# A change to a kernel

A Trainium2 kernel in raw Bass. Each change is traced through the code before it is run; then its result is given, and at the end why.

## The inputs

From the reference program:

~~~python
kernel_name = 'mk_seq_preln_d1_jaxref_r8_e2c8a8'
~~~

The reference program's inputs, by name, type and shape:

~~~text
L0_attn_x: float32 [8, 256, 128]
L0_attn_Wqkv: float32 [3072, 128]
L0_attn_bqkv: float32 [3072]
L0_attn_Wout: float32 [128, 1024]
L0_attn_bout: float32 [128]
L0_attn_rel_k_emb: float32 [129, 64]
L0_attn_rel_v_emb: float32 [129, 64]
L0_attn_alphas_raw: float32 [3, 16]
L0_ffn_base_w: float32 [128, 128]
L0_ffn_base_b: float32 [128]
L0_ffn_lora_A: float32 [128, 8]
L0_ffn_lora_B: float32 [8, 8, 128]
L0_ffn_router_w: float32 [8, 128]
L0_ffn_router_b: float32 [8]
~~~

## The kernel

This version passes the check below. Parts that the changes do not touch are left out, as marked.

~~~python
import numpy as np
import concourse.bass as bass
from concourse import mybir
from contextlib import ExitStack
def preln_attention_ffn(nc: bass.Bass, x_d, wqkv_d, bqkv_d, wout_d, bout_d, relk_d, relv_d, relvc_d, alphas_d,
                        wffn_d, bffn_d, lorab_d, out_d):
    f32, bf16 = mybir.dt.float32, mybir.dt.bfloat16
    ALU, ACT = mybir.AluOpType, mybir.ActivationFunctionType
    AX = mybir.AxisListType
    B, N, DIM = x_d.shape
    P = 128
    VOCAB, DH = relv_d.shape
    MAXREL = (VOCAB - 1) // 2
    NP = wqkv_d.shape[1] // (3 * P)
    ORDER = alphas_d.shape[1] // NP
    TOPK = 32
    ROUNDS = TOPK // 8
    SCALE = DH ** -0.5
    E_ = 8
    R_ = lorab_d.shape[0] // E_
    SCALING = 16 / R_
    EPS = 1e-5
    T = N // P
    TILES = B * T
    PAIRS = B * NP
    HEADS = 2 * PAIRS
    LOW = -3.0e38
    STEEP = 2.0 ** 64
    WIN = 192
    FILL = MAXREL - 1
    DYN = P + FILL
    ROW = 2 * DYN + P
    LEFT = MAXREL
    AROW = 2 * WIN + 2 * MAXREL
    FFN = DIM + E_ + R_
    DRING = 4
    band_d = [nc.dram_tensor(f"band_scratch{i}", (P, 2 * ROW), f32).ap() for i in range(2)]
    diag_d = [nc.dram_tensor(f"diag_scratch{i}", (P, AROW), f32).ap() for i in range(DRING)]
    ctx = ExitStack()
    with ctx:
        def sb(name, shape, dt=f32):
            return ctx.enter_context(nc.sbuf_tensor(name, shape, dt))
        def sem(name):
            return ctx.enter_context(nc.semaphore(name))
        ident = sb("ident", [P, P])
        ones = sb("ones", [P, P])
# ... lines 47 to 66 left out
        stats = sb("stats", [P, TILES, 6])
        mv = sb("mv", [P, TILES, 2])
        std = sb("std", [P, TILES])
        rstd = sb("rstd", [P, TILES])
        xn = sb("xn", [P, TILES, DIM])
        xnT = sb("xnT", [P, B * N])
# ... lines 73 to 76 left out
        skew = [sb(f"skew{i}", [P, 2, T, WIN]) for i in range(2)]
        s_sb = [sb(f"s_sb{i}", [P, T, N]) for i in range(4)]
        top8 = [sb(f"top8_{i}", [P, T, TOPK]) for i in range(2)]
        work = [sb(f"work{t}", [P, 2, N]) for t in range(T)]
        pen = [sb(f"pen{i}", [P, T, N]) for i in range(2)]
        nmax = [sb(f"nmax{i}", [P, T]) for i in range(2)]
        limit = [sb(f"limit{i}", [P, T]) for i in range(2)]
        rsum = [sb(f"rsum{i}", [P, T]) for i in range(2)]
        rinv = [sb(f"rinv{i}", [P, T]) for i in range(2)]
        a_sb = [sb(f"a_sb{i}", [P, T, N]) for i in range(3)]
        aT = [sb(f"aT{i}", [P, 2, T, N]) for i in range(4)]
        clip = [sb(f"clip{i}", [P, 2, T, MAXREL]) for i in range(2)]
        diag = [sb(f"diag{i}", [P, 2, T, P]) for i in range(2)]
        diagT = [sb(f"diagT{i}", [P, 2, T, P]) for i in range(2)]
        r1T = [sb(f"r1T{i}", [P, N]) for i in range(3)]
        r2T = [sb(f"r2T{i}", [P, N]) for i in range(2)]
        r3T = [sb(f"r3T{i}", [P, N]) for i in range(2)]
        rows = [sb(f"rows{i}", [P, 2, T, P]) for i in range(2)]
        y_sb, yn, ynT, o_sb = x_sb, xn, xnT, xn
        ffn = sb("ffn", [P, TILES, FFN])
        warm = sb("warm", [P, 1])
        shift = sb("shift", [P, TILES])
        lmax = sb("lmax", [P, TILES])
        gate = sb("gate", [P, TILES, E_])
        gsum = sb("gsum", [P, TILES])
        ginv = sb("ginv", [P, TILES])
        gbf = sb("gbf", [P, TILES, E_], bf16)
        z_sb = sb("z_sb", [P, TILES, E_, R_])
        zT = sb("zT", [P, B, P])
        def pb(name):
            return ctx.enter_context(nc.psum_tensor(name, [P, 512], f32))
        ps_qk, ps_p0, ps_p1, ps_s0, ps_s1, ps_a, ps_d, ps_y = (
            pb(n) for n in ("ps_qk", "ps_p0", "ps_p1", "ps_s0", "ps_s1", "ps_a", "ps_d", "ps_y"))
        ps_p, ps_s = [ps_p0, ps_p1], [ps_s0, ps_s1]
        ps_v, ps_r1, ps_r2, ps_r3, ps_rows = ps_qk, ps_d, ps_p1, ps_p0, ps_d
        ps_x = [ps_s0, ps_s1, ps_s0, ps_s1, ps_y]
        ps_f = [ps_s0, ps_s1, ps_s0, ps_s1, ps_s0, ps_s1, ps_s0, ps_p0]
        ps_z = [ps_qk, ps_a, ps_d]
        ps_l = [ps_s0, ps_s1, ps_qk, ps_a, ps_p0, ps_p1]
        x_in = [sem(f"x_in{g}") for g in range(TILES // 4)]
# ... lines 117 to 127 left out
        s_ready, s_saved, s_added = sem("s_ready"), sem("s_saved"), sem("s_added")
        top_step, nmax_done = sem("top_step"), sem("nmax_done")
        limit_done, ramp_done, pen_added = sem("limit_done"), sem("ramp_done"), sem("pen_added")
        exp_done, rinv_done, normed = sem("exp_done"), sem("rinv_done"), sem("normed")
        diag_out = [sem(f"diag_out{i}") for i in range(DRING)]
        diag_in = [sem(f"diag_in{i}") for i in range(DRING)]
# ... lines 134 to 137 left out
        r1_saved, r2_saved, r3_saved = sem("r1_saved"), sem("r2_saved"), sem("r3_saved")
        rows_ready, rows_saved = sem("rows_ready"), sem("rows_saved")
        proj_done, y_done, y_stats = sem("proj_done"), sem("y_done"), sem("y_stats")
        std2_done, yn_done, ynT_ready, ynT_saved = sem("std2_done"), sem("yn_done"), sem("ynT_ready"), sem("ynT_saved")
        f_ready, f_saved = sem("f_ready"), sem("f_saved")
        lmax_done, gate_exp = sem("lmax_done"), sem("gate_exp")
        z_done, zT_ready, zT_saved = sem("z_done"), sem("zT_ready"), sem("zT_saved")
# ... lines 145 to 148 left out
        def on(p):
            return 0 <= p < PAIRS
        def past(p):
            return min(p + 1, PAIRS)
        def reach(eng, semaphore, value):
            if value > 0:
                eng.wait_ge(semaphore, value)
        def ring(eng, semaphores, i):
            if i >= 0:
                eng.wait_ge(semaphores[i % len(semaphores)], 16 * (i // len(semaphores) + 1))
        SLOTS = range(-3, PAIRS + 4)
        MADE = 1 + 1 + 1 + 4 + 1 + 1 + 1
        DONE = TILES - T
        GROUPS = TILES // 4
        @block.sync
        def _(sp):
# ... lines 165 to 182 left out
            def load_wout():
                for dst, src in ((wout[:], wout_d.rearrange("(h p) n -> p h n", p=P)), (bout[:], bout_d.to_broadcast([P, DIM]))):
                    sp.dma_start(dst, src).then_inc(wout_in, 16)
                for i in range(DRING):
                    dst = bass.AP(diag_d[i].tensor, 0, [[AROW, P], [LEFT + 2 * WIN, 2], [1, LEFT]])
                    sp.dma_start(dst, zeros[:, 0:2 * LEFT].rearrange("p (h c) -> p h c", h=2)).then_inc(scratch_zero, 16)
            def load_ffn():
                for dst, src in ((wffn[:], wffn_d), (bffn[:, 0:DIM + E_], bffn_d.to_broadcast([P, DIM + E_])),
                                 (lorab[0:E_ * R_, :], lorab_d), (lorab[E_ * R_:P, :], lorab_d)):
                    sp.dma_start(dst, src).then_inc(ffn_in, 16)
            def send_a(g):
                sp.wait_ge(normed, T * (g + 1))
                if g < DRING:
                    sp.wait_ge(scratch_zero, 16 * (2 + DRING))
                ring(sp, diag_in, g - DRING)
                src = bass.AP(a_sb[g % 3][:].tensor, 0, [[T * N, P], [N + MAXREL, T], [1, WIN]])
                dst = bass.AP(diag_d[g % DRING].tensor, LEFT, [[AROW, P], [WIN, T], [1, WIN]])
                sp.dma_start(dst, src).then_inc(diag_out[g % DRING], 16)
            def fetch_diagonals(g):
                p = g // 2
                ring(sp, diag_out, g)
                reach(sp, g_ready, p - 1)
                src = bass.AP(diag_d[g % DRING].tensor, 0, [[AROW + 1, P], [LEFT + WIN + 1, T], [1, P]])
                sp.dma_start(diag[p % 2][:, g % 2, :, :], src).then_inc(diag_in[g % DRING], 16)
# ... lines 207 to 239 left out
        def _(pool):
            nc.gpsimd.memset(ones[:], 1.0).then_inc(made, 1)
            nc.gpsimd.memset(zeros[:], 0.0).then_inc(made, 1)
            pool.wait_ge(made, 2)
            nc.gpsimd.affine_select(out=ident[:], in_=ones[:], compare_op=ALU.is_equal, fill=0.0, base=0,
                                    pattern=[[-1, P]], channel_multiplier=1).then_inc(made, 1)
            for h in range(2):
                nc.gpsimd.affine_select(out=mask[:, h, 0, :], in_=ones[:, 0:MAXREL], compare_op=ALU.is_ge, fill=0.0,
                                        base=-1, pattern=[[1, MAXREL]], channel_multiplier=-1).then_inc(made, 1)
                nc.gpsimd.affine_select(out=mask[:, h, 1, :], in_=ones[:, 0:MAXREL], compare_op=ALU.is_ge, fill=0.0,
                                        base=-1 - MAXREL, pattern=[[-1, MAXREL]], channel_multiplier=1).then_inc(made, 1)
            pool.wait_ge(made, 7)
            nc.gpsimd.tensor_scalar(mask[:, :, 1, :], mask[:, :, 1, :], -1.0, 1.0, ALU.mult, ALU.mult).then_inc(made, 1)
            nc.gpsimd.memset(bffn[:, DIM + E_:FFN], 0.0).then_inc(made, 1)
            nc.gpsimd.memset(warm[:], 1.0).then_inc(made, 1)
            def add_skew(g):
                p = g // 2
                ring(pool, skew_in, g)
                pool.wait_ge(s_saved, g + 1)
                near = bass.AP(s_sb[g % 4][:].tensor, 0, [[T * N, P], [N + MAXREL, T], [1, WIN]])
                nc.gpsimd.tensor_tensor(near, near, skew[p % 2][:, g % 2, :, :], ALU.add).then_inc(s_added, 1)
            def negative_max(g):
                pool.wait_ge(top_step, 14 * g + 2)
                reach(pool, exp_done, T * (g - 1))
                nc.gpsimd.tensor_scalar(nmax[g % 2][:], top8[g % 2][:, :, 0], -1.0, 1.0, ALU.mult,
                                        ALU.mult).then_inc(nmax_done, 1)
            def scale_limit(g):
                pool.wait_ge(top_step, 14 * (g + 1))
                reach(pool, ramp_done, T * (g - 1))
                nc.gpsimd.tensor_scalar(limit[g % 2][:], top8[g % 2][:, :, TOPK - 1], STEEP, 1.0, ALU.mult,
                                        ALU.mult).then_inc(limit_done, 1)
            def fill_band(p):
                pool.wait_ge(band_saved, 2 * (p + 1))
                edges = bass.AP(band[p % 2][:].tensor, FILL, [[2 * T * DYN, P], [T * DYN, 2], [2 * P - 1, 2], [0, FILL]])
                beyond = bass.AP(band[p % 2][:].tensor, 0, [[2 * T * DYN, P], [T * DYN, 2], [FILL + 2 * P, 2], [1, FILL]])
                nc.gpsimd.tensor_scalar(beyond, edges, 1.0, 1.0, ALU.mult, ALU.mult).then_inc(band_filled, 1)
            def add_penalty(g):
                pool.wait_ge(ramp_done, T * (g + 1))
                nc.gpsimd.tensor_tensor(s_sb[g % 4][:], s_sb[g % 4][:], pen[g % 2][:], ALU.subtract).then_inc(pen_added, 1)
            def normalise(g):
                pool.wait_ge(rinv_done, g + 1)
                for t in range(T):
                    nc.gpsimd.tensor_scalar(a_sb[g % 3][:, t, :], a_sb[g % 3][:, t, :], rinv[g % 2][:, t:t + 1], 1.0,
                                            ALU.mult, ALU.mult).then_inc(normed, 1)
            def clip_block(p):
                pool.wait_ge(t_saved, 2 * p + 2)
                reach(pool, r1_ready, 2 * (p - 1))
                src = bass.AP(aT[p % 4][:].tensor, MAXREL, [[2 * T * N, P], [T * N, 2], [N + MAXREL, T], [1, MAXREL]])
                nc.gpsimd.tensor_tensor(clip[p % 2][:], src, mask[:], ALU.mult).then_inc(clipped, 1)
            def slot(q):
                if on(q - 1):
                    scale_limit(2 * q - 1)
                if on(q - 2):
                    clip_block(q - 2)
                if on(q):
                    negative_max(2 * q)
                if on(q - 1):
                    add_penalty(2 * q - 1)
                if on(q + 2):
                    fill_band(q + 2)
                if on(q):
                    add_skew(2 * q + 1)
                if on(q - 1):
                    normalise(2 * q - 1)
                if on(q):
                    scale_limit(2 * q)
                    negative_max(2 * q + 1)
                    add_penalty(2 * q)
                if on(q + 1):
                    add_skew(2 * q + 2)
                if on(q):
                    normalise(2 * q)
            def scale_wout(i):
                pool.wait_ge(alpha_done, 1)
                pool.wait_ge(wout_in, 16 * 2)
                nc.gpsimd.tensor_tensor(wk[:, i, :, :], wout[:], al[:, :, i:i + 1].to_broadcast([P, NP, DIM]),
                                        ALU.mult).then_inc(wk_done, 1)
            def add_bout(g):
                pool.wait_ge(xn_done, TILES)
                nc.gpsimd.tensor_tensor(x_sb[:, 4 * g:4 * g + 4, :], x_sb[:, 4 * g:4 * g + 4, :],
                                        bout[:].unsqueeze(1).to_broadcast([P, 4, DIM]), ALU.add).then_inc(xb_done, 1)
            def second_normal(a, e):
                for i in range(a, e):
                    nc.gpsimd.tensor_scalar(yn[:, i, :], y_sb[:, i, :], rstd[:, i:i + 1], shift[:, i:i + 1], ALU.mult,
                                            ALU.add).then_inc(yn_done, 1)
            def add_base(i, a, e):
                pool.wait_ge(f_saved, e // T)
                pool.wait_ge(y_done, e // T)
                nc.gpsimd.tensor_tensor(y_sb[:, a:e, :], y_sb[:, a:e, :], ffn[:, a:e, 0:DIM], ALU.add).then_inc(by_done, 1)
            for q in range(-3, PAIRS - 1):
                slot(q)
                if 1 <= q <= ORDER:
                    scale_wout(q - 1)
                if ORDER < q <= ORDER + GROUPS:
                    add_bout(q - ORDER - 1)
            q = PAIRS - 1
            scale_limit(2 * q - 1)
            clip_block(q - 2)
            negative_max(2 * q)
            add_penalty(2 * q - 1)
            add_skew(2 * q + 1)
            normalise(2 * q - 1)
            scale_limit(2 * q)
            negative_max(2 * q + 1)
            add_penalty(2 * q)
            pool.wait_ge(y_stats, 2)
            second_normal(0, 4)
            normalise(2 * q)
            scale_limit(2 * q + 1)
            clip_block(q - 1)
            add_penalty(2 * q + 1)
            second_normal(4, 8)
            normalise(2 * q + 1)
            second_normal(8, DONE)
            clip_block(q)
            for i, (a, e) in enumerate(((0, 4), (4, 8), (8, DONE), (DONE, TILES))):
                add_base(i, a, e)
        @block.scalar
        def _(act):
            for dst, src, semaphore in ((relk[0:DH, :], relk_d, relk_in), (relk[DH:P, :], relk_d, relk_in),
                                        (bqkv[:], bqkv_d.rearrange("p (h c) -> p h c", h=NP), cols_in)):
                act.dma_start(dst, src).then_inc(semaphore, 16)
            act.wait_ge(var_done, 1)
            nc.scalar.activation(std[:, 0:4], mv[:, 0:4, 1], ACT.Sqrt).then_inc(std_done, 1)
            def save_xnT(g):
                act.wait_ge(xnT_ready, g + 1)
                nc.scalar.copy(xnT[:, g * 4 * P:(g + 1) * 4 * P], ps_y[:]).then_inc(xnT_saved, 1)
            def save_aT(g):
                p = g // 2
                act.wait_ge(t_ready, g + 1)
                reach(act, r3_ready, 2 * (p - 3))
                nc.scalar.copy(aT[p % 4][:, g % 2, :, :].rearrange("p c n -> p (c n)"), ps_a[:]).then_inc(t_saved, 1)
            def ramp(g):
                act.wait_ge(limit_done, g + 1)
                reach(act, pen_added, g - 1)
                for t in range(T):
                    nc.scalar.activation(pen[g % 2][:, t, :], s_sb[g % 4][:, t, :], ACT.Relu, bias=limit[g % 2][:, t:t + 1],
                                         scale=-STEEP).then_inc(ramp_done, 1)
            def exponent(g):
                act.wait_ge(pen_added, g + 1)
                act.wait_ge(nmax_done, g + 1)
                reach(act, t_ready, g - 2)
                ring(act, diag_out, g - 3)
                reach(act, rinv_done, g - 1)
                for t in range(T):
                    nc.scalar.activation(a_sb[g % 3][:, t, :], s_sb[g % 4][:, t, :], ACT.Exp, bias=nmax[g % 2][:, t:t + 1],
                                         scale=1.0, accum_out=rsum[g % 2][:, t:t + 1]).then_inc(exp_done, 1)
            def save_queries(p):
# ... lines 388 to 400 left out
            def save_band(p):
                for h in range(2):
                    ring(act, band_out, 2 * p + h - 4)
                    act.wait_ge(p_ready, 2 * p + h + 1)
                    nc.scalar.copy(band[p % 2][:, h, FILL:FILL + 2 * P], ps_p[h][:, 0:2 * P]).then_inc(band_saved, 1)
            def save_scores(p):
                for h in range(2):
                    act.wait_ge(s_ready, 2 * p + h + 1)
                    reach(act, exp_done, T * (2 * p + h - 3))
                    nc.scalar.copy(s_sb[(2 * p + h) % 4][:].rearrange("p t n -> p (t n)"), ps_s[h][:]).then_inc(s_saved, 1)
            def save_diagonals(p):
                act.wait_ge(g_ready, p + 1)
                reach(act, r1_ready, 2 * (p - 1))
                nc.scalar.copy(diagT[p % 2][:].rearrange("p h t n -> p (h t n)"), ps_d[:]).then_inc(g_saved, 1)
            def save_values(p):
                act.wait_ge(v_ready, p + 1)
                reach(act, r1_ready, 2 * (p - 1))
                nc.scalar.copy(v_sb[p % 2][:].rearrange("p t d -> p (t d)"), ps_v[:, 0:N]).then_inc(v_saved, 1)
            def save_first(p):
                hp = p % NP
                act.wait_ge(r1_ready, 2 * p + 2)
                reach(act, proj_done, p - 2)
                for t in range(T):
                    nc.scalar.activation(r1T[p % 3][:, t * P:(t + 1) * P], ps_r1[:, t * P:(t + 1) * P], ACT.Identity,
                                         bias=rcol[:, hp, t:t + 1], scale=1.0).then_inc(r1_saved, 1)
            def save_second(p):
                act.wait_ge(r2_ready, 2 * p + 2)
                reach(act, proj_done, p - 1)
                nc.scalar.copy(r2T[p % 2][:], ps_r2[:, 0:N]).then_inc(r2_saved, 1)
            def save_third(p):
                act.wait_ge(r3_ready, 2 * p + 2)
                reach(act, proj_done, p - 1)
                nc.scalar.copy(r3T[p % 2][:], ps_r3[:, 0:N]).then_inc(r3_saved, 1)
            def save_rows(q):
                i = q - 2
                a, e = (0 if on(q - 2) else 1), (2 if on(q - 3) else 1)
                act.wait_ge(rows_ready, i + 1)
                reach(act, r2_ready, 2 * (i - 1))
                reach(act, r3_ready, 2 * (i - 2))
                nc.scalar.copy(rows[i % 2][:, a:e, :, :].rearrange("p r t d -> p (r t d)"),
                               ps_rows[:, a * N:e * N]).then_inc(rows_saved, 1)
            def slot(q):
# ... lines 443 to 465 left out
                if on(q - 1):
                    save_aT(2 * q - 1)
                    save_values(q - 1)
                if on(q - 2):
                    save_rows(q)
            def root(a, e):
                nc.scalar.activation(std[:, a:e], mv[:, a:e, 1], ACT.Sqrt).then_inc(std2_done, 1)
            def save_ynT(g, a, e):
                act.wait_ge(ynT_ready, g + 1)
                nc.scalar.copy(ynT[:, a * P:e * P], ps_x[g][:, 0:(e - a) * P]).then_inc(ynT_saved, 1)
            def gate_weights(i, a, e):
                act.wait_ge(lmax_done, i + 1)
                nc.scalar.activation(gate[:, a:e, :], gate[:, a:e, :], ACT.Exp).then_inc(gate_exp, 1)
            def save_zT(i, a, e):
                act.wait_ge(zT_ready, i + 1)
                nc.scalar.mul(zT[:, a:e, :].rearrange("p b n -> p (b n)"), ps_z[i][:, 0:(e - a) * P],
                              SCALING).then_inc(zT_saved, 1)
# ... lines 483 to 485 left out
            act.wait_ge(var_done, 2)
            nc.scalar.activation(std[:, 4:TILES], mv[:, 4:TILES, 1], ACT.Sqrt).then_inc(std_done, 1)
            for q in (-2, -1):
                save_band(q + 2)
                if on(q + 1):
                    save_scores(q + 1)
                save_queries(q + 3)
            act.wait_ge(late_in, 16 * 8)
            nc.scalar.activation(al[:], al[:], ACT.Exp, scale=-1.0).then_inc(alpha_exp, 1)
            act.wait_ge(relv_done, 2 * T + 1)
            for q in range(0, PAIRS):
                slot(q)
                if 0 <= q < GROUPS - 1:
                    save_xnT(q + 1)
                if q == PAIRS - 2:
                    act.wait_ge(y_stats, 1)
                    root(0, DONE)
            q = PAIRS
            ramp(2 * q - 1)
            save_aT(2 * q - 2)
            save_diagonals(q - 2)
            save_ynT(0, 0, 4)
            save_ynT(1, 4, 8)
            exponent(2 * q - 1)
            save_second(q - 3)
            save_third(q - 4)
            save_first(q - 2)
            save_ynT(2, 8, 12)
            save_ynT(3, 12, DONE)
            save_values(q - 1)
            save_aT(2 * q - 1)
            save_rows(q)
            save_second(q - 2)
            save_third(q - 3)
            save_diagonals(q - 1)
            save_first(q - 1)
            save_rows(q + 1)
            save_second(q - 1)
            save_third(q - 2)
            gate_weights(0, 0, DONE)
            save_rows(q + 2)
            nc.scalar.activation(warm[:, 0:1], warm[:, 0:1], ACT.Sqrt).then_inc(warmed, 1)
            save_third(q - 1)
            save_zT(0, 0, 4)
            save_zT(1, 4, B - 1)
            act.wait_ge(y_stats, 3)
            root(DONE, TILES)
            act.wait_ge(warmed, 1)
            nc.scalar.activation(warm[:, 0:1], warm[:, 0:1], ACT.Exp).then_inc(warmed, 1)
            save_ynT(4, DONE, TILES)
            gate_weights(1, DONE, TILES)
            save_zT(2, B - 1, B)
        @block.vector
        def _(dve):
            steps = [0]
            def own(ins):
                steps[0] += 1
                ins.then_inc(dve_p, 1)
                dve.wait_ge(dve_p, steps[0])
            def moments(a, e):
                for i in range(a, e):
                    if i % 4 == 0:
                        dve.wait_ge(x_in[i // 4], 16)
                    nc.vector.bn_stats(stats[:, i, :], x_sb[:, i, :]).then_inc(row_stats, 1)
                for i in range(a, e):
                    dve.wait_ge(row_stats, a + i + 1)
                    nc.vector.bn_aggr(mv[:, i, :], stats[:, i, :]).then_inc(row_stats, 1)
                dve.wait_ge(row_stats, 2 * e)
                nc.vector.tensor_scalar(mv[:, a:e, 1], mv[:, a:e, 1], EPS, None, ALU.add).then_inc(var_done, 1)
            def normal_rows(a, e):
                own(nc.vector.reciprocal(rstd[:, a:e], std[:, a:e]))
                for i in range(a, e):
                    nc.vector.tensor_scalar(xn[:, i, :], x_sb[:, i, :], mv[:, i, 0:1], rstd[:, i:i + 1],
                                            ALU.subtract, ALU.mult).then_inc(xn_done, 1)
            moments(0, 4)
            dve.wait_ge(std_done, 1)
            normal_rows(0, 4)
            dve.wait_ge(relk_in, 32)
            own(nc.vector.tensor_scalar(relkt[:, 0, :], relk[:, 0:P], relk[:, P:VOCAB], None, ALU.subtract))
            nc.vector.tensor_scalar(relkt[:, 1, :], relk[:, 1:VOCAB], relk[:, 0:1], None, ALU.subtract).then_inc(relk_done, 1)
            dve.wait_ge(cols_in, 16)
            nc.vector.tensor_scalar(kcol[:], bqkv[:, :, 1], SCALE, None, ALU.mult).then_inc(cols_done, 1)
            moments(4, TILES)
            dve.wait_ge(std_done, 2)
            normal_rows(4, TILES)
            dve.wait_ge(late_in, 16 * 8)
            for t in range(T):
                nc.vector.tensor_scalar(rcol[:, :, t], bqkv[:, :, 2], relvc[:, t:t + 1], None, ALU.add).then_inc(relv_done, 1)
                nc.vector.tensor_tensor(relv[:, t, :], relv[:, t, :], edge[:, t, :], ALU.subtract).then_inc(relv_done, 1)
            nc.vector.tensor_tensor(clipv[:], edge[:, 1, :], edge[:, 0, :], ALU.subtract).then_inc(relv_done, 1)
            STEPS = T * (2 * ROUNDS - 1)
            def divide(g):
                dve.wait_ge(exp_done, T * (g + 1))
                reach(dve, normed, T * (g - 1))
                nc.vector.reciprocal(rinv[g % 2][:], rsum[g % 2][:]).then_inc(rinv_done, 1)
            def top(g):
                m, s = top8[g % 2], s_sb[g % 4]
                step = STEPS * g
                dve.wait_ge(s_added, g + 1)
                reach(dve, nmax_done, g - 1)
                reach(dve, limit_done, g - 1)
                for n in range(ROUNDS):
                    for t in range(T):
                        src = s[:, t, :] if n == 0 else work[t][:, (n - 1) % 2, :]
                        if n:
                            dve.wait_ge(top_step, step - T + 1)
                        nc.vector.max(m[:, t, 8 * n:8 * n + 8], src).then_inc(top_step, 1)
                        step += 1
                    if n < ROUNDS - 1:
                        for t in range(T):
                            src = s[:, t, :] if n == 0 else work[t][:, (n - 1) % 2, :]
                            dve.wait_ge(top_step, step - T + 1)
                            nc.vector.match_replace(work[t][:, n % 2, :], m[:, t, 8 * n:8 * n + 8], src,
                                                    LOW).then_inc(top_step, 1)
                            step += 1
                    if n == 2 and g > 0:
                        divide(g - 1)
            def add_projection(b):
                i = slice(T * b, T * (b + 1))
                dve.wait_ge(xb_done, GROUPS)
                dve.wait_ge(proj_done, NP * (b + 1))
                nc.vector.tensor_tensor(y_sb[:, i, :], ps_y[:, 0:T * DIM].rearrange("p (t c) -> p t c", t=T), y_sb[:, i, :],
                                        ALU.add).then_inc(y_done, 1)
            def row_moments(b):
                n = 2 * TILES + 2 * T * b
                dve.wait_ge(y_done, b + 1)
                for t in range(T):
                    nc.vector.bn_stats(stats[:, T * b + t, :], y_sb[:, T * b + t, :]).then_inc(row_stats, 1)
                for t in range(T):
                    dve.wait_ge(row_stats, n + t + 1)
                    nc.vector.bn_aggr(mv[:, T * b + t, :], stats[:, T * b + t, :]).then_inc(row_stats, 1)
            def ready_variance(a, e):
                dve.wait_ge(row_stats, 2 * TILES + 2 * e)
                nc.vector.tensor_scalar(mv[:, a:e, 1], mv[:, a:e, 1], EPS, None, ALU.add).then_inc(y_stats, 1)
            def add_layer_bias(b):
                dve.wait_ge(f_ready, b + 1)
                nc.vector.tensor_tensor(ffn[:, T * b:T * (b + 1), :],
                                        ps_f[b][:, 0:T * FFN].rearrange("p (t c) -> p t c", t=T),
                                        bffn[:].unsqueeze(1).to_broadcast([P, T, FFN]), ALU.add).then_inc(f_saved, 1)
            def low_rank(i, a, e):
                n = e - a
                dve.wait_ge(f_saved, e // T)
                own(nc.vector.tensor_reduce(lmax[:, a:e], ffn[:, a:e, DIM:DIM + E_], AX.X, ALU.max))
                nc.vector.tensor_tensor(gate[:, a:e, :], ffn[:, a:e, DIM:DIM + E_],
                                        lmax[:, a:e].unsqueeze(2).to_broadcast([P, n, E_]), ALU.subtract).then_inc(lmax_done, 1)
                dve.wait_ge(gate_exp, i + 1)
                own(nc.vector.tensor_reduce(gsum[:, a:e], gate[:, a:e, :], AX.X, ALU.add))
                own(nc.vector.reciprocal(ginv[:, a:e], gsum[:, a:e]))
                own(nc.vector.tensor_tensor(gbf[:, a:e, :], gate[:, a:e, :],
                                            ginv[:, a:e].unsqueeze(2).to_broadcast([P, n, E_]), ALU.mult))
                nc.vector.tensor_tensor(z_sb[:, a:e, :, :], gbf[:, a:e, :].unsqueeze(3).to_broadcast([P, n, E_, R_]),
                                        ffn[:, a:e, DIM + E_:FFN].unsqueeze(2).to_broadcast([P, n, E_, R_]),
                                        ALU.mult).then_inc(z_done, 1)
            def send_rows(i, a, e):
                dve.wait_ge(by_done, (2, 3, 4)[i])
                for t in range(T):
                    dve.wait_ge(l_ready, T * i + t + 1)
                    nc.vector.tensor_tensor(o_sb[:, T * a + t:T * e:T, :],
                                            ps_l[T * i + t][:, 0:(e - a) * DIM].rearrange("p (i d) -> p i d", d=DIM),
                                            y_sb[:, T * a + t:T * e:T, :], ALU.add).then_inc(o_done, 1)
            for g in range(HEADS):
                top(g)
                if g == 0:
                    dve.wait_ge(alpha_exp, 1)
                    own(nc.vector.tensor_scalar(al[:], al[:], 1.0, None, ALU.add))
                    nc.vector.reciprocal(al[:], al[:]).then_inc(alpha_done, 1)
                q = g // 2
                if g == 2 * (PAIRS - 3):
                    ready_variance(0, DONE)
                if g == 2 * (PAIRS - 1) - 1:
                    dve.wait_ge(std2_done, 1)
                    own(nc.vector.reciprocal(rstd[:, 0:DONE], std[:, 0:DONE]))
                    nc.vector.scalar_tensor_tensor(shift[:, 0:DONE], mv[:, 0:DONE, 0], -1.0, rstd[:, 0:DONE], ALU.mult,
                                                   ALU.mult).then_inc(y_stats, 1)
                if g % 2 == 0 and q >= NP + 4 and q % NP == 4:
                    add_projection(q // NP - 1)
                    row_moments(q // NP - 1)
            divide(HEADS - 1)
            dve.wait_ge(ffn_in, 64)
            for b in range(B - 1):
                add_layer_bias(b)
            low_rank(0, 0, DONE)
            add_projection(B - 1)
            row_moments(B - 1)
            dve.wait_ge(row_stats, 4 * TILES)
            nc.vector.tensor_scalar(mv[:, DONE:TILES, 1], mv[:, DONE:TILES, 1], EPS, None, ALU.add).then_inc(y_stats, 1)
            send_rows(0, 0, 4)
            dve.wait_ge(std2_done, 2)
            own(nc.vector.reciprocal(rstd[:, DONE:TILES], std[:, DONE:TILES]))
            for i in range(DONE, TILES):
                nc.vector.tensor_scalar(yn[:, i, :], y_sb[:, i, :], mv[:, i, 0:1], rstd[:, i:i + 1],
                                        ALU.subtract, ALU.mult).then_inc(yn_done, 1)
            send_rows(1, 4, B - 1)
            add_layer_bias(B - 1)
            low_rank(1, DONE, TILES)
            send_rows(2, B - 1, B)
        @block.tensor
        def _(pe):
            mm, transpose = nc.tensor.matmul, nc.tensor.transpose
            def normal_columns(g):
                pe.wait_ge(xn_done, 4 * (g + 1))
                reach(pe, xnT_saved, g)
                for i in range(4):
                    last = transpose(ps_y[:, i * P:(i + 1) * P], xn[:, 4 * g + i, :], ident[:])
                last.then_inc(xnT_ready, 1)
            def attention_columns(g):
                pe.wait_ge(normed, T * (g + 1))
                reach(pe, t_saved, g)
                for c in range(T):
                    for t in range(T):
                        last = transpose(ps_a[:, c * N + t * P:c * N + (t + 1) * P],
                                         a_sb[g % 3][:, t, c * P:(c + 1) * P], ident[:])
                last.then_inc(t_ready, 1)
            def queries_and_keys(p):
# ... lines 700 to 711 left out
                mm(ps_k, wqkv[:, hp, P:2 * P], xnT[:, b * N:(b + 1) * N], start=True,
                   stop=True).then_inc(qk_ready, 1)
            def values(p):
                b, hp = divmod(p, NP)
                pe.wait_ge(qk_saved, 2 * past(p + 4))
                reach(pe, v_saved, p)
                for c in range(T):
                    last = mm(ps_v[:, c * P:(c + 1) * P], xnT[:, b * N + c * P:b * N + (c + 1) * P],
                              wqkv[:, hp, 2 * P:3 * P], start=True, stop=True)
                last.then_inc(v_ready, 1)
# ... lines 722 to 734 left out
            def scores(p):
                pe.wait_ge(qk_saved, 2 * p + 2)
                reach(pe, s_saved, 2 * p)
                for t in range(T):
                    for h in range(2):
                        d = slice(h * DH, (h + 1) * DH)
                        last = mm(ps_s[h][:, t * N:(t + 1) * N], q_sb[p % 3][d, t * P:(t + 1) * P], k_sb[p % 3][d, :],
                                  start=True, stop=True)
                        if t == T - 1:
                            last.then_inc(s_ready, 1)
            def diagonal_columns(p):
                for g in (2 * p, 2 * p + 1):
                    ring(pe, diag_in, g)
                reach(pe, rows_saved, p)
                for h in range(2):
                    for t in range(T):
                        last = transpose(ps_d[:, (h * T + t) * P:(h * T + t + 1) * P], diag[p % 2][:, h, t, :], ident[:])
                last.then_inc(g_ready, 1)
            def first_power(p):
                pe.wait_ge(v_saved, p + 1)
                pe.wait_ge(t_saved, 2 * p + 2)
                pe.wait_ge(g_saved, p + 1)
                pe.wait_ge(clipped, p + 1)
                for c in range(T):
                    for h in range(2):
                        d = slice(h * DH, (h + 1) * DH)
                        mm(ps_r1[d, 0:N], v_sb[p % 2][:, c, d], aT[p % 4][:, h, c, :], start=(c == 0), stop=False)
                for t in range(T):
                    for h in range(2):
                        d = slice(h * DH, (h + 1) * DH)
                        mm(ps_r1[d, t * P:(t + 1) * P], relv[:, t, :], diagT[p % 2][:, h, t, :], start=False, stop=False)
                for h in range(2):
                    d = slice(h * DH, (h + 1) * DH)
                    mm(ps_r1[d, MAXREL:MAXREL + P], clipv[:], clip[p % 2][:, h, :, :].rearrange("p t n -> p (t n)"),
                       start=False, stop=True).then_inc(r1_ready, 1)
            def next_power(ps, r, i, p, ready):
                for c in range(T):
                    for h in range(2):
                        d = slice(h * DH, (h + 1) * DH)
                        last = mm(ps[d, 0:N], r[:, i, c, d], aT[p % 4][:, h, c, :], start=(c == 0), stop=(c == T - 1))
                        if c == T - 1:
                            last.then_inc(ready, 1)
            def project(p):
                b, hp = divmod(p, NP)
                pe.wait_ge(wk_done, ORDER)
                pe.wait_ge(r1_saved, 2 * p + 2)
                pe.wait_ge(r2_saved, p + 1)
                if hp == 0:
                    reach(pe, y_done, b)
                for i, r in enumerate((r1T[p % 3], r2T[p % 2], r3T[p % 2])):
                    if i == 2:
                        pe.wait_ge(r3_saved, p + 1)
                    for t in range(T):
                        last = mm(ps_y[:, t * DIM:(t + 1) * DIM], r[:, t * P:(t + 1) * P], wk[:, i, hp, :],
                                  start=(hp == 0 and i == 0 and t == 0), stop=(hp == NP - 1 and i == ORDER - 1 and t == T - 1))
                last.then_inc(proj_done, 1)
            def second_power(p):
                pe.wait_ge(rows_saved, p + 1)
                pe.wait_ge(band_saved, 2 * past(p + 5))
                reach(pe, r2_saved, p)
                next_power(ps_r2, rows[p % 2], 0, p, r2_ready)
            def third_power(p):
                pe.wait_ge(rows_saved, p + 2)
                pe.wait_ge(band_saved, 2 * past(p + 6))
                reach(pe, r3_saved, p)
                next_power(ps_r3, rows[(p + 1) % 2], 1, p, r3_ready)
            def powers_back(q):
                pe.wait_ge(r1_saved, 2 * past(q - 2))
                reach(pe, r2_saved, q - 2)
                for i, r in ((0, r1T[(q - 2) % 3]), (1, r2T[(q - 3) % 2])):
                    if on(q - 2 - i):
                        for t in range(T):
                            last = transpose(ps_rows[:, (i * T + t) * P:(i * T + t + 1) * P], r[:, t * P:(t + 1) * P],
                                             ident[:])
                last.then_inc(rows_ready, 1)
            def slot(q):
# ... lines 811 to 831 left out
                if on(q - 2):
                    powers_back(q)
            def second_columns(g, a, e):
                pe.wait_ge(yn_done, e)
                reach(pe, ynT_saved, g - 1)
                for i in range(a, e):
                    last = transpose(ps_x[g][:, (i - a) * P:(i - a + 1) * P], yn[:, i, :], ident[:])
                last.then_inc(ynT_ready, 1)
            def layer(b):
                pe.wait_ge(ynT_saved, 4 if b < B - 1 else 5)
                reach(pe, f_saved, b - 1)
                for t in range(T):
                    i = b * T + t
                    last = mm(ps_f[b][:, t * FFN:(t + 1) * FFN], ynT[:, i * P:(i + 1) * P], wffn[:], start=True, stop=True)
                last.then_inc(f_ready, 1)
            def middle_columns(i, a, e):
                pe.wait_ge(z_done, 1 if e < B else 2)
                for b in range(a, e):
                    last = transpose(ps_z[i][:, (b - a) * P:(b - a + 1) * P],
                                     z_sb[:, T * b:T * (b + 1), :, :].rearrange("p t e r -> p (t e r)"), ident[:])
                last.then_inc(zT_ready, 1)
            def experts(i, a, e):
                pe.wait_ge(zT_saved, i + 1)
                for b in range(a, e):
                    for t in range(T):
                        z = slice(t * E_ * R_, (t + 1) * E_ * R_)
                        last = mm(ps_l[T * i + t][:, (b - a) * DIM:(b - a + 1) * DIM], zT[z, b, :], lorab[z, :],
                                  start=True, stop=True)
                        if b == e - 1:
                            last.then_inc(l_ready, 1)
            pe.wait_ge(made, MADE)
            normal_columns(0)
            queries_and_keys(0)
            for q in (-2, -1):
                relative_keys(q + 2)
                if on(q + 1):
                    scores(q + 1)
                queries_and_keys(q + 3)
            pe.wait_ge(relv_done, 2 * T + 1)
            for q in range(0, PAIRS):
                slot(q)
                if 0 <= q < GROUPS - 1:
                    normal_columns(q + 1)
            q = PAIRS
            pe.wait_ge(ffn_in, 64)
            attention_columns(2 * q - 2)
            second_columns(0, 0, 4)
            diagonal_columns(q - 2)
            second_power(q - 3)
            third_power(q - 4)
            second_columns(1, 4, 8)
            first_power(q - 2)
            values(q - 1)
            second_columns(2, 8, 12)
            project(q - 4)
            attention_columns(2 * q - 1)
            powers_back(q)
            second_columns(3, 12, DONE)
            second_power(q - 2)
            third_power(q - 3)
            layer(0)
            diagonal_columns(q - 1)
            layer(1)
            first_power(q - 1)
            layer(2)
            project(q - 3)
            powers_back(q + 1)
            layer(3)
            layer(4)
            second_power(q - 1)
            third_power(q - 2)
            layer(5)
            powers_back(q + 2)
            layer(6)
            project(q - 2)
            third_power(q - 1)
            middle_columns(0, 0, 4)
            middle_columns(1, 4, B - 1)
            project(q - 1)
            experts(0, 0, 4)
            experts(1, 4, B - 1)
            second_columns(4, DONE, TILES)
            layer(B - 1)
            middle_columns(2, B - 1, B)
            experts(2, B - 1, B)
def kernel(L0_attn_x, L0_attn_Wqkv, L0_attn_bqkv, L0_attn_Wout, L0_attn_bout, L0_attn_rel_k_emb,
           L0_attn_rel_v_emb, L0_attn_alphas_raw, L0_ffn_base_w, L0_ffn_base_b, L0_ffn_lora_A, L0_ffn_lora_B,
           L0_ffn_router_w, L0_ffn_router_b):
    import concourse.bacc as bacc
    from concourse.bass_utils import run_bass_kernel_spmd
    f = {k: np.asarray(v) for k, v in dict(
        x=L0_attn_x, wqkv=L0_attn_Wqkv, bqkv=L0_attn_bqkv, wout=L0_attn_Wout, bout=L0_attn_bout,
        relk=L0_attn_rel_k_emb, relv=L0_attn_rel_v_emb, alphas=L0_attn_alphas_raw, bw=L0_ffn_base_w,
        bb=L0_ffn_base_b, la=L0_ffn_lora_A, lb=L0_ffn_lora_B, rw=L0_ffn_router_w, rb=L0_ffn_router_b).items()}
    inner, dim = f["wqkv"].shape[0] // 3, f["wqkv"].shape[1]
    pairs = inner // 128
    w = f["wqkv"].reshape(3, pairs, 128, dim).transpose(3, 1, 0, 2).reshape(dim, -1)
    relv = f["relv"][::-1]
    ins = {
# ... lines 931 to 933 left out
        "wout": f["wout"].T,
        "bout": f["bout"][None, :],
        "relk": f["relk"][::-1].T,
        "relv": relv,
        "relvc": np.stack([relv[-1], relv[0]], axis=1),
        "alphas": f["alphas"].T.reshape(pairs, 2, -1).transpose(1, 0, 2).reshape(2, -1),
        "wffn": np.concatenate([f["bw"].T, f["rw"].T, f["la"]], axis=1),
        "bffn": np.concatenate([f["bb"], f["rb"]])[None, :],
        "lorab": f["lb"].reshape(-1, f["lb"].shape[2]),
    }
    nc = bacc.Bacc("TRN2", target_bir_lowering=False, num_devices=1)
    arrays, args = {}, []
    for name, a in ins.items():
        a = np.ascontiguousarray(a)
        arrays[f"in_{name}"] = a
        args.append(nc.dram_tensor(f"in_{name}", a.shape, mybir.dt.from_np(a.dtype), kind="ExternalInput").ap())
    args.append(nc.dram_tensor("out_0", f["x"].shape, mybir.dt.float32, kind="ExternalOutput").ap())
# ... lines 951 to 954 left out
~~~

## The check

Each version is built for the chip and then run in the instruction-level simulator with its race detector on. The run must end, and the outputs must be finite and agree with the reference within bounds. A version can fail by a data race, a semaphore race, a deadlock, NaN or inf, wrong values, a read of memory that it has not written, or a refusal by the build. The simulator fills memory that was never written with NaN and refuses most reads of bytes that still belong to an earlier tile. The race detector takes semaphore waits and drains, with what follows from them, as order. Queue order serves between TensorE's matmuls and transposes, except in the row-tile case below; on another engine it does not order a compute instruction's write after an earlier compute instruction's read, whatever the distance. It also counts as data races, when nothing orders them, two engines on one PSUM bank and 32-partition quadrant, reads included; two matmuls from different row tiles of one tiling mode into one bank and quadrant; and two Pool instructions in which different Q7 cores both read or both write the same 16 partitions, the cores being counted from each operand's start partition. A wait on an engine's compute instruction covers its earlier compute instructions. Most reads of SBUF or PSUM bytes last written under another tensor's name are refused, padding included.

## Change 1, to the kernel above

~~~diff
--- before.py
+++ after.py
@@ -25,6 +25,7 @@
     PAIRS = B * NP
     HEADS = 2 * PAIRS
     LOW = -3.0e38
+    PENALTY = 1.0e30
     STEEP = 2.0 ** 64
     WIN = 192
     FILL = MAXREL - 1
@@ -95,7 +96,6 @@
         y_sb, yn, ynT, o_sb = x_sb, xn, xnT, xn
         ffn = sb("ffn", [P, TILES, FFN])
         warm = sb("warm", [P, 1])
-        shift = sb("shift", [P, TILES])
         lmax = sb("lmax", [P, TILES])
         gate = sb("gate", [P, TILES, E_])
         gsum = sb("gsum", [P, TILES])
@@ -318,12 +318,10 @@
                 pool.wait_ge(xn_done, TILES)
                 nc.gpsimd.tensor_tensor(x_sb[:, 4 * g:4 * g + 4, :], x_sb[:, 4 * g:4 * g + 4, :],
                                         bout[:].unsqueeze(1).to_broadcast([P, 4, DIM]), ALU.add).then_inc(xb_done, 1)
-            def second_normal(a, e):
-                for i in range(a, e):
-                    nc.gpsimd.tensor_scalar(yn[:, i, :], y_sb[:, i, :], rstd[:, i:i + 1], shift[:, i:i + 1], ALU.mult,
-                                            ALU.add).then_inc(yn_done, 1)
             def add_base(i, a, e):
                 pool.wait_ge(f_saved, e // T)
+                if i == 2:
+                    pool.wait_ge(z_done, 1)
                 pool.wait_ge(y_done, e // T)
                 nc.gpsimd.tensor_tensor(y_sb[:, a:e, :], y_sb[:, a:e, :], ffn[:, a:e, 0:DIM], ALU.add).then_inc(by_done, 1)
             for q in range(-3, PAIRS - 1):
@@ -342,15 +340,8 @@
             scale_limit(2 * q)
             negative_max(2 * q + 1)
             add_penalty(2 * q)
-            pool.wait_ge(y_stats, 2)
-            second_normal(0, 4)
             normalise(2 * q)
-            scale_limit(2 * q + 1)
             clip_block(q - 1)
-            add_penalty(2 * q + 1)
-            second_normal(4, 8)
-            normalise(2 * q + 1)
-            second_normal(8, DONE)
             clip_block(q)
             for i, (a, e) in enumerate(((0, 4), (4, 8), (8, DONE), (DONE, TILES))):
                 add_base(i, a, e)
@@ -501,34 +492,33 @@
                     act.wait_ge(y_stats, 1)
                     root(0, DONE)
             q = PAIRS
-            ramp(2 * q - 1)
             save_aT(2 * q - 2)
+            exponent(2 * q - 1)
             save_diagonals(q - 2)
+            save_second(q - 3)
+            save_third(q - 4)
+            save_values(q - 1)
+            save_aT(2 * q - 1)
+            save_first(q - 2)
             save_ynT(0, 0, 4)
             save_ynT(1, 4, 8)
-            exponent(2 * q - 1)
-            save_second(q - 3)
-            save_third(q - 4)
-            save_first(q - 2)
+            save_rows(q)
+            save_diagonals(q - 1)
+            save_second(q - 2)
+            save_first(q - 1)
             save_ynT(2, 8, 12)
             save_ynT(3, 12, DONE)
-            save_values(q - 1)
-            save_aT(2 * q - 1)
-            save_rows(q)
-            save_second(q - 2)
             save_third(q - 3)
-            save_diagonals(q - 1)
-            save_first(q - 1)
             save_rows(q + 1)
             save_second(q - 1)
             save_third(q - 2)
+            save_rows(q + 2)
+            save_third(q - 1)
             gate_weights(0, 0, DONE)
-            save_rows(q + 2)
             nc.scalar.activation(warm[:, 0:1], warm[:, 0:1], ACT.Sqrt).then_inc(warmed, 1)
-            save_third(q - 1)
             save_zT(0, 0, 4)
             save_zT(1, 4, B - 1)
-            act.wait_ge(y_stats, 3)
+            act.wait_ge(y_stats, 2)
             root(DONE, TILES)
             act.wait_ge(warmed, 1)
             nc.scalar.activation(warm[:, 0:1], warm[:, 0:1], ACT.Exp).then_inc(warmed, 1)
@@ -614,6 +604,22 @@
                 for t in range(T):
                     dve.wait_ge(row_stats, n + t + 1)
                     nc.vector.bn_aggr(mv[:, T * b + t, :], stats[:, T * b + t, :]).then_inc(row_stats, 1)
+            def mask_last(g):
+                dve.wait_ge(top_step, STEPS * (g + 1))
+                dve.wait_ge(pen_added, g - 1)
+                for t in range(T):
+                    own(nc.vector.tensor_scalar(pen[g % 2][:, t, :], s_sb[g % 4][:, t, :], top8[g % 2][:, t, TOPK - 1:TOPK],
+                                                PENALTY, ALU.is_lt, ALU.mult))
+                nc.vector.tensor_tensor(s_sb[g % 4][:], s_sb[g % 4][:], pen[g % 2][:], ALU.subtract).then_inc(pen_added, 1)
+            def normalise_last(g):
+                dve.wait_ge(rinv_done, g + 1)
+                for t in range(T):
+                    nc.vector.tensor_scalar(a_sb[g % 3][:, t, :], a_sb[g % 3][:, t, :], rinv[g % 2][:, t:t + 1], None,
+                                            ALU.mult).then_inc(normed, 1)
+            def second_normal(a, e):
+                for i in range(a, e):
+                    nc.vector.tensor_scalar(yn[:, i, :], y_sb[:, i, :], mv[:, i, 0:1], rstd[:, i:i + 1],
+                                            ALU.subtract, ALU.mult).then_inc(yn_done, 1)
             def ready_variance(a, e):
                 dve.wait_ge(row_stats, 2 * TILES + 2 * e)
                 nc.vector.tensor_scalar(mv[:, a:e, 1], mv[:, a:e, 1], EPS, None, ALU.add).then_inc(y_stats, 1)
@@ -652,15 +658,16 @@
                 q = g // 2
                 if g == 2 * (PAIRS - 3):
                     ready_variance(0, DONE)
-                if g == 2 * (PAIRS - 1) - 1:
-                    dve.wait_ge(std2_done, 1)
-                    own(nc.vector.reciprocal(rstd[:, 0:DONE], std[:, 0:DONE]))
-                    nc.vector.scalar_tensor_tensor(shift[:, 0:DONE], mv[:, 0:DONE, 0], -1.0, rstd[:, 0:DONE], ALU.mult,
-                                                   ALU.mult).then_inc(y_stats, 1)
                 if g % 2 == 0 and q >= NP + 4 and q % NP == 4:
                     add_projection(q // NP - 1)
                     row_moments(q // NP - 1)
+            mask_last(HEADS - 1)
+            dve.wait_ge(std2_done, 1)
+            own(nc.vector.reciprocal(rstd[:, 0:DONE], std[:, 0:DONE]))
+            second_normal(0, 4)
             divide(HEADS - 1)
+            normalise_last(HEADS - 1)
+            second_normal(4, DONE)
             dve.wait_ge(ffn_in, 64)
             for b in range(B - 1):
                 add_layer_bias(b)
@@ -672,9 +679,7 @@
             send_rows(0, 0, 4)
             dve.wait_ge(std2_done, 2)
             own(nc.vector.reciprocal(rstd[:, DONE:TILES], std[:, DONE:TILES]))
-            for i in range(DONE, TILES):
-                nc.vector.tensor_scalar(yn[:, i, :], y_sb[:, i, :], mv[:, i, 0:1], rstd[:, i:i + 1],
-                                        ALU.subtract, ALU.mult).then_inc(yn_done, 1)
+            second_normal(DONE, TILES)
             send_rows(1, 4, B - 1)
             add_layer_bias(B - 1)
             low_rank(1, DONE, TILES)
@@ -875,36 +880,37 @@
             q = PAIRS
             pe.wait_ge(ffn_in, 64)
             attention_columns(2 * q - 2)
-            second_columns(0, 0, 4)
             diagonal_columns(q - 2)
             second_power(q - 3)
             third_power(q - 4)
+            values(q - 1)
+            attention_columns(2 * q - 1)
+            first_power(q - 2)
+            second_columns(0, 0, 4)
             second_columns(1, 4, 8)
-            first_power(q - 2)
-            values(q - 1)
+            powers_back(q)
+            project(q - 4)
+            diagonal_columns(q - 1)
+            second_power(q - 2)
+            first_power(q - 1)
             second_columns(2, 8, 12)
-            project(q - 4)
-            attention_columns(2 * q - 1)
-            powers_back(q)
             second_columns(3, 12, DONE)
-            second_power(q - 2)
             third_power(q - 3)
             layer(0)
-            diagonal_columns(q - 1)
+            powers_back(q + 1)
+            project(q - 3)
             layer(1)
-            first_power(q - 1)
+            second_power(q - 1)
+            third_power(q - 2)
             layer(2)
-            project(q - 3)
-            powers_back(q + 1)
+            powers_back(q + 2)
             layer(3)
             layer(4)
-            second_power(q - 1)
-            third_power(q - 2)
+            third_power(q - 1)
             layer(5)
-            powers_back(q + 2)
             layer(6)
             project(q - 2)
-            third_power(q - 1)
+            project(q - 1)
             middle_columns(0, 0, 4)
             middle_columns(1, 4, B - 1)
             project(q - 1)
~~~

### Trace

1. The diff, hunk by hunk.
 - Constants: adds `PENALTY`.
 - SBUF: drops `shift`.
 - Pool helpers: `second_normal` leaves; `add_base` gains `z_done >= 1` for `i == 2`.
 - Pool tail: drops the `y_stats` wait, three `second_normal` calls, and `scale_limit`, `add_penalty`, `normalise` of head HEADS-1.
 - ACT tail: `ramp(2q-1)` goes, the saves are reordered, and `y_stats` 3 becomes 2.
 - DVE helpers: `mask_last` (pen, s_sb, top8, `pen_added`), `normalise_last` (a_sb, rinv, `normed`), `second_normal` (yn, y_sb, mv, rstd, `yn_done`).
 - DVE loop and tail: the std2 block moves behind the loop and the new calls are added; the last `yn` loop becomes a call.
 - PE tail: reordered over ps_a, ps_d, ps_p0, ps_p1, ps_s0, ps_s1 and ps_y; `+project(q - 1)` is added behind `project(q - 2)`.

2. Sizes. `ps_f` has 8 entries, so B = 8; `ps_x` and the calls up to `DONE` fit T = 2, TILES = 16, DONE = 14. In each tail, q = PAIRS on PE and ACT and PAIRS-1 on Pool.

3. `pen_added` now has two incrementers. Pool gives HEADS-1 increments (heads 0 to HEADS-2) and DVE gives one. Can DVE's increment stand in for Pool's head HEADS-2 in `exponent(HEADS-2)`, which waits for HEADS-1? `mask_last` itself asks only for HEADS-2. But `top(HEADS-1)` runs `divide(HEADS-2)` at n = 2, which waits `exp_done >= T*(HEADS-1)`. Those exponents had already waited for Pool's increment, so DVE's always comes last.

4. `normed` likewise: Pool gives T*(HEADS-1), DVE the last T. Could DVE's meet the wait of `attention_columns(HEADS-2)`? `normalise_last` follows `divide(HEADS-1)`, which waits all of `exp_done`. ACT now issues `save_aT(2q-2)` before `exponent(2q-1)`, and its `t_ready >= HEADS-1` comes from PE, which had waited `normed >= T*(HEADS-1)`. Pool's increments therefore all precede DVE's.

5. Operands of `mask_last`. pen[1] was last read by Pool for head HEADS-3, covered by `pen_added >= HEADS-2`. s_sb was completed by add_skew, covered by `s_added` in `top`. top8 is finished: `top_step >= STEPS*HEADS`. The subtraction reads pen after `own`. All operands are fp32 SBUF with [P,1] scalars, which VectorE takes. Each penalised score drops by 1e30, so its exponential is 0, which is finite.

6. `second_normal` on DVE. rstd is behind `own`; mv column 0 is behind the `row_stats` wait in `ready_variance`; y_sb is behind `y_done`. Pool's `add_base(0,...)` overwrites y_sb[0:4] only after `f_saved >= 2`, an increment of a DVE instruction later than every `second_normal` up to DONE. The other trips wait for 4, 7 and 8. `add_base(3)` touches tiles 14 and 15, and `f_saved >= 8` follows the last `second_normal`. No open write after read here.

7. `y_stats`: `ready_variance` gives 1, the tail tensor_scalar gives 2, and ACT waits 2 for `root(DONE, TILES)`. The count matches after the removal.

8. Does the new PE and ACT order deadlock?
 - `attention_columns(2q-1)` needs t_saved HEADS-1 (ACT's first tail save) and normed T*HEADS, which needs `exponent(2q-1)`, ACT's second item.
 - `first_power(q-2)` needs v_saved q-1, g_saved q-1 and clipped q-1. `save_diagonals(q-2)` waits only `g_ready` q-1, already issued by PE.
 - `powers_back(q)` needs r1_saved 2(q-1); ACT's `save_first(q-2)` stands before.
 - `diagonal_columns(q-1)` needs rows_saved q-1, met by `save_rows(q)`.
 - `second_power(q-1)` needs rows_saved q from `save_rows(q+1)`, and `save_second(q-1)` needs proj_done q-2 from `project(q-3)`, issued earlier.
 - `third_power(q-1)` needs rows_saved q+1 and r3_saved q-1; `save_rows(q+2)` and `save_third(q-2)` stand in ACT before `gate_weights`.
 The order makes progress. Parts of `slot` are left out; the tail's first items only need what the old tail's first items needed.

9. Banks ps_s0 and ps_s1: `second_columns(0)` waits `yn_done >= 4`, after `top(HEADS-1)`, hence after all `s_saved`. `second_columns(2)` waits ynT_saved 1 and (3) waits 2. `layer(0)` waits 4.

10. The PE tail's last lines in the new version read `layer(6)`, `project(q - 2)`, `project(q - 1)`, `middle_columns(0, 0, 4)`, `middle_columns(1, 4, B - 1)`, `project(q - 1)`, `experts(0, 0, 4)`. Is the second one real? Counting the hunk, the old side has 36 lines and the new side 37, as its header says; the old side has one `project(q - 1)` and the new side two. So it is issued twice.

11. What the first copy does: b = 7, hp = NP-1, so no start and no `y_done` wait. It adds pair PAIRS-1 to ps_y and raises `proj_done` to PAIRS = NP*B. The second copy waits `wk_done`, `r1_saved`, `r2_saved`, `r3_saved`, all met. It issues six matmuls again with start false, adding into ps_y[:, 0:T*DIM].

12. Who reads ps_y? DVE `add_projection(B - 1)` waits `xb_done >= GROUPS` and `proj_done >= NP*B`, satisfied by the first copy. Is the second copy ordered against it? On PE, `middle_columns` waits `z_done >= 1`, incremented at the end of `low_rank(0, 0, DONE)`, which stands before `add_projection` on DVE. That orders the second copy after low_rank only. No PE wait between there and the second copy names `y_done` 8, and no DVE wait asks for `proj_done` PAIRS+1. The read and the matmul writes hit the same bank and all quadrants, unordered. The Trainium skill's PSUM page calls a TensorE write with a VectorE read on one bank and quadrant a collision.

13. Other effects of the copy: if its writes landed before the read, batch 7 would count the last pair twice, giving wrong values. `second_columns(4)` later overwrites ps_y with transposes in PE order, after `yn_done` 16. The extra `proj_done` increment meets no other wait wrongly, since all increments come from PE in order.

14. Weighing: the two shared semaphores close through `exp_done` and `save_aT`, the tail order makes progress, and `add_base` closes on `f_saved`. The duplicate `project(q - 1)` remains, with no ordering on any schedule against DVE's read of ps_y. The forecast is a data race on that bank, with double-counted values only a consequence behind it.

Verdict before the run: it fails with a data race (chance of passing: 3 in 100).

### Result

The version failed with a data race.

~~~text
PsumBankConflict: PSUM bank conflict (core 0): PE WRITE(ps_y) and the earlier DVE READ(ps_y) both use PSUM bank 7, partitions 0-31, and nothing orders them: the earlier instruction is DVE instruction #2052 and engine PE is only synchronized with DVE instructions through #2051.
Prior Instruction I-12105 : DVE TensorTensor wait:S[proj_done]>=64 out=[dt.float32@x_sb_set+1792:[[2048, 128], [1, 256]]] in=[dt.float32@ps_y_set:[[512, 128], [1, 256]], dt.float32@x_sb_set+1792:[[2048, 128], [1, 256]]] op=AluOpType.add  update:S[y_done]++1
Current Instruction I-17787 :  PE Matmult wait:S[r2_saved]>=64 out=[dt.float32@ps_y_set:[[512, 128], [1, 128]]] in=[dt.float32@wk_set+896:[[3072, 128], [1, 128]], dt.float32@r1T0_set:[[256, 128], [1, 128]]] start_tensor_calc=False stop_tensor_calc=False tile_size=(128, 128) tile_position=(0, 0) 
~~~

## Trying a fix

Steps 10 to 12 found this: DVE #2052 is `add_projection(B - 1)`, released at `proj_done` 64, and I-17787 is a Matmult of the second `project(q - 1)` into `ps_y`, bank 7. One issue is needed; dropping the added line keeps the unchanged one behind `middle_columns`, and the reordering stays.

~~~diff
--- before.py
+++ after.py
@@ -911,5 +911,4 @@
             layer(6)
             project(q - 2)
-            project(q - 1)
             middle_columns(0, 0, 4)
             middle_columns(1, 4, B - 1)
~~~

With one `project(q - 1)`, `proj_done` reaches 64 only after the last accumulation, so DVE reads `ps_y` afterwards; the transposes of `second_columns(4)` wait for `yn_done` 16 behind that read. The remaining call waits on nothing DVE gives after `low_rank(0, 0, DONE)`, so no cycle arises. A fault elsewhere in the reordered tail could have been hidden, but its bank and buffer reuse recounts clean, which weighs for a pass. Chance of passing: 90 in 100.

The patched version passed the check.

The run confirms that one `project(q - 1)` closes the conflict; it was not run on a chip. The patch cures the fault and adds no order. It gives up the earlier place directly behind `project(q - 2)`. Deleting the later call instead would keep that place. The forecast's "bank and buffer reuse recounts clean" rests in part on left-out `slot` lines, and the pass proves no reordered hunk alone.

## Why change 1 failed

The check counts a TensorE write and a VectorE read on one bank and quadrant as a race unless waits or drains order them. Before the change, `add_projection(B - 1)` waited for the only `project(q - 1)`, and the next write, `second_columns(4, DONE, TILES)`, waited for `yn_done` 16, after that read. In the changed tail the added first call already brings `proj_done` to 64, and the kept second call waits for nothing behind the read.

A chip could be harmed too. The Trainium skill's PSUM page has a TensorE write and a VectorE read of one bank and quadrant at the same time raise an error and mostly return wrong data. By the code, matmuls landing before the read would count the last pair twice. Neither was run.

The trace in hindsight. The forecast was right. Steps 10 to 12 decided it, and they hold.

Step 8 is false where it says "`save_diagonals(q-2)` waits only `g_ready` q-1". The code also has `reach(act, r1_ready, 2 * (p - 1))`, here 2 * 61 = 122, supplied by `first_power` up to pair 60. Those calls likely stand in the left-out `slot` lines.

Step 1's list of banks for the PE tail leaves out `ps_qk`: `values(q - 1)` moved as well, and it writes `ps_v`, which is `ps_qk`. Its words "the std2 block moves behind the loop" hold only for the wait and the reciprocal: the `shift` instruction and its `y_stats` increment are dropped.

Step 8's closing sentence about the tail's first items also leans on left-out lines. The patched version keeps the rest of the reordered tail and the shared `pen_added` and `normed`, and it passed, which settles those doubts for the check.

To carry over. When a change moves a matmul call within a hand-ordered TensorE tail, count its calls on both sides. If one is duplicated, check whether the first copy's semaphore already releases the PSUM reader and whether the second is ordered after that reader. Order alone does not make the copy right: an accumulating matmul issued twice ahead of the read adds its product twice.
